# A change to a kernel

A Trainium2 kernel in raw Bass. Each change is traced through the code before it is run; then its result is given, and at the end why.

## The inputs

From the reference program:

~~~python
kernel_name = 'mk_early_fusion_embed_d4_tok_img768_r4_b00562'
~~~

The reference program's inputs, by name, type and shape:

~~~text
x: float32 [16, 3, 84, 84]
x_txt: int32 [16, 77]
L0_tok_conv_w: float32 [192, 3, 16, 16]
L0_tok_conv_b: float32 [192]
L0_tok_pos_table: float32 [1024, 192]
L0_txt_token_embeddings: float32 [50257, 192]
L0_attn_position_embeds: float32 [511, 192]
L0_attn_Wq: float32 [4, 48, 192]
L0_attn_Wk: float32 [4, 48, 192]
L0_attn_bk: float32 [768]
L0_attn_Wv: float32 [4, 48, 48]
L0_attn_bv: float32 [192]
L0_attn_r_kernel: float32 [192, 12, 64]
L0_attn_r_w_bias: float32 [12, 64]
L0_attn_r_r_bias: float32 [12, 64]
L0_attn_Wo: float32 [192, 192]
L0_attn_bo: float32 [192]
L0_attn_gamma: float32 [192]
L0_attn_beta: float32 [192]
L0_ffn_slots: float32 [64, 192]
L0_ffn_scale: float32 [64]
L0_ffn_fc1_weight: float32 [64, 192, 768]
L0_ffn_fc1_bias: float32 [64, 768]
L0_ffn_fc2_weight: float32 [64, 768, 192]
L0_ffn_fc2_bias: float32 [64, 192]
L0_ffn_norm_weight: float32 [192]
L1_attn_ln1_g: float32 [192]
L1_attn_ln1_b: float32 [192]
L1_attn_in_proj_w: float32 [192, 768]
L1_attn_conv_w: float32 [384, 4]
L1_attn_conv_b: float32 [384]
L1_attn_out_proj_w: float32 [384, 192]
L1_attn_ln2_g: float32 [192]
L1_attn_ln2_b: float32 [192]
L1_attn_qkv_w: float32 [192, 576]
L1_attn_qkv_b: float32 [576]
L1_attn_attn_proj_w: float32 [192, 192]
L1_attn_attn_proj_b: float32 [192]
L1_attn_ln3_g: float32 [192]
L1_attn_ln3_b: float32 [192]
L1_attn_ffn1_w: float32 [192, 768]
L1_attn_ffn1_b: float32 [768]
L1_attn_ffn2_w: float32 [768, 192]
L1_attn_ffn2_b: float32 [192]
L1_ffn_router_w: float32 [8, 192]
L1_ffn_w1: float32 [8, 512, 192]
L1_ffn_w2: float32 [8, 192, 512]
L2_attn_w_q: float32 [192, 768]
L2_attn_w_k: float32 [192, 768]
L2_attn_w_v: float32 [192, 768]
L2_attn_w_o: float32 [768, 192]
L2_attn_b_o: float32 [192]
L2_ffn_in_weight: float32 [768, 192]
L2_ffn_in_bias: float32 [768]
L2_ffn_out_weight: float32 [768, 192]
L3_attn_W_qkv: float32 [192, 576]
L3_attn_b_qkv: float32 [576]
L3_ffn_router_w: float32 [8, 192]
L3_ffn_w1: float32 [8, 192, 768]
L3_ffn_b1: float32 [8, 768]
L3_ffn_w2: float32 [8, 768, 192]
L3_ffn_b2: float32 [8, 192]
~~~

## The kernel

This version passes the check below. Parts that the changes do not touch are left out, as marked.

~~~python
from contextlib import ExitStack, contextmanager
import numpy as np
import concourse.bass as bass
from concourse import mybir
F32 = mybir.dt.float32
I32 = mybir.dt.int32
ACT = mybir.ActivationFunctionType
ALU = mybir.AluOpType
AX = mybir.AxisListType
NB = 16
T = 102
NPATCH = 25
D = 192
KD = 96
GB = 4
NG = NB // GB
TG = GB * T
HEADS = 12
HPU = 3
UPB = HEADS // HPU
TU = HPU * T
FF = 768
FT = FF // 128
NSLOT = 64
NE = 8
I1 = 512
INNER = 384
CT3 = INNER // 128
KCONV = 4
RING = 4
NREL = 2 * T - 1
VOCAB = 50257
KP = 768
EPS = 1e-5
POS_PAIRS = ((0, 1), (3, 4), (2, 6), (5, 9), (7, 8), (10, 11))
MARKS = tuple(range(8))
# ... lines 37 to 39 left out
SBANKS, TBANKS, OBANKS, XBANKS, FBANKS = (0, 1), (2, 3), (4, 5), (6, 7), (2, 3, 6, 7)
class Count:
    def __init__(self, who, notes):
        self.who, self.notes = who, notes
        self.total, self.turn, self.per = {}, {}, {}
        self.i = None
        self.loops = 0
        self.turns_of_banks = {}
    def now(self, name):
        n = self.total.get(name, 0) + self.turn.get(name, 0)
        per = self.per.get(name, 0)
        return n + self.i * per if self.i is not None and per else n
    def one(self, name, by=1):
        self.turn[name] = self.turn.get(name, 0) + by
        return by
    def take(self, name, by=1):
        self.one(name, by)
        return self.now(name)
    def bank(self, banks):
        n = self.turns_of_banks.get(banks, 0)
        self.turns_of_banks[banks] = n + 1
        return banks[n % len(banks)]
    def first_banks(self):
        self.turns_of_banks = {}
    def _settle(self, times):
        for name, n in self.turn.items():
            self.total[name] = self.total.get(name, 0) + n * times
        self.turn, self.per, self.turns_of_banks = {}, {}, {}
        self.i = None
    @contextmanager
    def loop(self, engine, times):
        self._settle(1)
        key = (self.who, self.loops)
        self.loops += 1
        self.per = dict(self.notes.get(key, {}))
        with engine.Fori(0, times) as i:
            self.i = i
            yield i
            self.notes[key] = dict(self.turn)
        self._settle(times)
def build(nc, t, out, scratch, flat, notes):
    ctx = ExitStack()
    with ctx:
        def sb(name, shape, dt=F32):
            return ctx.enter_context(nc.sbuf_tensor(name, shape, dt))
        sem = {}
        def signal(*names):
            for name in names:
                sem[name] = ctx.enter_context(nc.semaphore(name))
        H = sb("H", [T, NB, D])
        XN = sb("XN", [T, GB, D])
        X1 = sb("X1", [T, GB, D])
        XT = sb("XT", [KD, 2, TG])
        QT = sb("QT", [128, 6, TG])
        KT = sb("KT", [128, 6, TG])
        PB = [sb(f"PB{j}", [T, 4, T]) for j in range(2)]
        PT = [sb(f"PT{j}", [T, 4, T]) for j in range(2)]
        V = sb("V", [T, GB * HEADS * 65])
        ON = [sb(f"ON{j}", [T, FF]) for j in range(2)]
        OT = [sb(f"OT{j}", [128, 6, T]) for j in range(2)]
        HT = sb("HT", [128, FT, TG])
        W1B = [sb(f"W1_{r}", [KD + 1, 2, FF]) for r in range(RING)]
        W1 = [w[0:KD] for w in W1B]
        W2 = [sb(f"W2_{r}", [128, FT, D]) for r in range(RING)]
        SLOTS = sb("SLOTS", [128, 2 * 2 * NSLOT * NB + NB * T])
        YT = SLOTS[0:KD, 0:2048].rearrange("p (k s b) -> p k s b", k=2, s=NSLOT)
        Y2T = SLOTS[0:KD, 2048:4096].rearrange("p (k s b) -> p k s b", k=2, s=NSLOT)
        XA = SLOTS[0:T, 0:NB * D].rearrange("p (b d) -> p b d", b=NB)
        CT = SLOTS[0:NSLOT, 4096:4096 + NB * T].rearrange("p (b t) -> p b t", b=NB)
        per_slot = lambda buf: buf[:].rearrange("p h t -> p (h t)")[:, 0:GB * NSLOT].rearrange(
            "p (b s) -> p b s", b=GB)
        LG4, CW, DW = per_slot(PT[0]), per_slot(PB[1]), per_slot(PT[1])
        DP = PB[0][0:NSLOT, :, :]
        Y2 = [ON[j][0:NSLOT, 0:D] for j in range(2)]
        flat_of = lambda buf, parts, c0, c1: buf[0:parts].rearrange("p k t -> p (k t)")[:, c0:c1]
        XS = flat_of(KT, KD + 1, 0, 2 * 128).rearrange("p (k s b) -> p k s b", k=2, s=RING)
        HR = flat_of(QT, 128, 0, FF)
        YR = flat_of(QT, 128, FF, FF + D)
        HS = HT[:, :, 0:128]
        SL, SL2 = ON[0][0:NSLOT, D:2 * D], ON[1][0:NSLOT, D:2 * D]
        ident = sb("ident", [128, 128])
        ones = sb("ones", [128, 128])
        marked = sb("marked", [1, 8])
        amarked = sb("amarked", [1, 8])
        expo = sb("expo", [128, 2, GB])
        ST = sb("ST", [T, GB, 6])
        MV = sb("MV", [T, GB, 2])
        VE = sb("VE", [T, GB])
        RS = sb("RS", [T, GB])
        MX = sb("MX", [T, GB])
        SM = sb("SM", [T, GB])
        RC = sb("RC", [T, GB])
        TS = sb("TS", [T, GB])
        IDS = sb("IDS", [T, NB], I32)
        LG = sb("LG", [T, NB, NE])
        E1 = [QT[0:T, j, 0:NB * NE].rearrange("p (b e) -> p b e", b=NB) for j in range(6)]
        E2 = [sb(f"E2_{j}", [T, NB]) for j in range(3)]
        RUN = sb("RUN", [T, NE])
        ORDER = sb("ORDER", [T, NB, NE])
        WT8 = KT[0:NE, 0:4, :].rearrange("p k (b t) -> p (k b) t", b=4)
        AREA = sb("AREA", [128, 13620])
        def area():
            at = [0]
            def piece(parts, *shape):
                n = int(np.prod(shape))
                ap = AREA[0:parts, at[0]:at[0] + n]
                at[0] += n
                assert at[0] <= 13620
                if len(shape) == 2:
                    ap = ap.rearrange("p (a b) -> p a b", a=shape[0])
                elif len(shape) == 3:
                    ap = ap.rearrange("p (a b c) -> p a b c", a=shape[0], b=shape[1])
                return ap
            return piece
# ... lines 154 to 159 left out
        QR = a0(128, 6, TG)
        PR = a0(T, HEADS, NREL)
        POS = [a0(T, HEADS, T) for _ in range(2)]
# ... lines 163 to 170 left out
        XALL = a1(KD, 2, NB * T)
# ... lines 172 to 187 left out
        rt3, bb1, bb2 = a2(KD, 2, NE), a2(128, NE, FT), a2(NE, D)
        psum = [ctx.enter_context(nc.psum_tensor(f"bank{k}", [128, 512], F32)) for k in range(8)]
# ... lines 190 to 193 left out
        signal("patches_loaded", "ids_loaded", "words_loaded", "w0_loaded", "w1_loaded", "w2_loaded",
# ... lines 195 to 199 left out
               "xn_ready", "xn_taken",
               "xt_ready",
               "xt_copied",
               "scores_ready",
               "probs_in", "probs_ready",
               "exp_ready",
               "pr_ready", "pr_stored", "pos_loaded0", "pos_loaded1", "pos_used",
               "conv_ready", "gate_ready", "gated",
               "slot_in", "yt_ready", "slot_rows",
               "attn0_done", "attn1_done",
               "router_ready", "out_ready", "out_stored")
        block = ctx.enter_context(nc.Block())
        def head(buf, h, per_tile, dk, cols):
            unit, j = h // HPU, h % HPU
            p = (unit % per_tile) * (128 // per_tile)
            return buf[p:p + dk, (unit // per_tile) * HPU + j, cols]
        def cols(bb):
            return slice(bb * T, (bb + 1) * T)
        UNITS = GB * UPB
        STEPS = UNITS + 4
        def last_of(step):
            return step // UPB if 0 <= step < UNITS and step % UPB == UPB - 1 else None
        @block.sync
        def _(sp):
            at = Count("sp", notes)
            def load(dst, src, name):
                sp.dma_start(dst, src).then_inc(sem[name], at.one(name, 16))
# ... lines 227 to 245 left out
            for dst, name in ((SL, "slots"), (slS, "slot_scale"), (nw0, "norm_weight"), (fb2, "fc2_bias"), (rt1, "router1")):
                load(dst if name == "slots" else dst[:], t[name], "slots_loaded")
            def fill_w1(r, w1, rounds=1):
                sp.wait_ge(sem[f"w1_used{r}"], at.now(f"w1_used{r}"))
                at.one(f"w1_used{r}", rounds)
                sp.dma_start(W1B[r][0:w1.shape[0], :, 0:w1.shape[2]], w1).then_inc(sem[f"w1_loaded{r}"], 16)
            def fill_w2(r, w2):
                sp.wait_ge(sem[f"w2_used{r}"], at.now(f"w2_used{r}"))
                at.one(f"w2_used{r}")
                sp.dma_start(W2[r][:, 0:w2.shape[1], :], w2).then_inc(sem[f"w2_loaded{r}"], 16)
            def fill(r, w1, w2):
                fill_w1(r, w1, NG)
                fill_w2(r, w2)
            def fill_slots(first):
                for r in range(RING):
                    fill_w1(r, t["fc1"][bass.ds(first + r, 1)].rearrange("o p k f -> (o p) k f"))
                for r in range(RING):
                    fill_w2(r, t["fc2"][bass.ds(first + r, 1)].rearrange("o p k f -> (o p) k f"))
            fill_slots(0)
            with at.loop(sp, NG) as g:
                for bb in range(GB):
                    here = scratch[bass.ds(g * GB + bb, 1)].rearrange("o t n -> (o t) n")
                    sp.wait_ge(sem["pr_ready"], at.take("pr_ready"))
                    sp.dma_start(here, PR.rearrange("p h n -> p (h n)")
                                 ).then_inc(sem["pr_stored"], at.one("pr_stored", 16))
                    sp.wait_ge(sem["pr_stored"], at.now("pr_stored"))
                    if bb < 2:
                        sp.wait_ge(sem["pos_used"], at.now("pos_used"))
                    else:
                        sp.wait_ge(sem["pos_used"], at.take("pos_used"))
# ... lines 276 to 281 left out
            def load_area(pieces, name):
                for dst, src, p in pieces:
                    load(dst, t[src].rearrange("(k p) n -> p k n", p=p) if p else t[src], name)
# ... lines 285 to 297 left out
                    sp.wait_ge(sem["attn1_done"], 1)
# ... lines 299 to 311 left out
        def _(pool):
            at = Count("pool", notes)
            def step(ins):
                ins.then_inc(sem["pool_step"], at.one("pool_step"))
                pool.wait_ge(sem["pool_step"], at.now("pool_step"))
# ... lines 317 to 336 left out
            def power(half, rows=T, width=GB):
                pool.wait_ge(sem["power_in"], at.take("power_in"))
                pool.tensor_tensor(RS[0:rows, 0:width], VE[0:rows, 0:width], expo[0:rows, half, 0:width],
                                   ALU.pow).then_inc(sem["power_out"], at.one("power_out"))
            power(1, NSLOT, 1)
            def powers(n):
                for _ in range(n):
                    power(0)
# ... lines 345 to 357 left out
            with at.loop(pool, NSLOT // RING) as j:
                for r in range(RING):
                    pool.wait_ge(sem[f"w1_used{r}"], at.now(f"w1_used{r}"))
                    at.one(f"w1_used{r}")
                pool.tensor_copy(XS[0:KD, :, :, 0:NB], YT[:, :, bass.ds(j * RING, RING), :]
                                 ).then_inc(sem["slot_rows"], at.one("slot_rows"))
            step(pool.memset(wqk1, 0.0))
            pool.wait_ge(sem["w1_loaded"], 16 * W1_LOADS)
            for k in range(2):
                for q in range(2):
# ... lines 368 to 371 left out
            def gate():
                for c in range(CT3):
                    pool.wait_ge(sem["gate_ready"], at.take("gate_ready"))
                    pool.tensor_tensor(QT[:, c, :], HT[:, c, :], HT[:, 3 + c, :], ALU.mult
                                       ).then_inc(sem["gated"], at.one("gated"))
            powers(2)
            with at.loop(pool, NG - 1):
                powers(2)
                gate()
            powers(1)
            gate()
            with at.loop(pool, 2 * NG - 1):
                powers(1)
            def router_copies():
                def copy(g):
                    pool.wait_ge(sem["xt_ready"], at.take("xt_ready"))
                    pool.tensor_copy(XALL[:, :, bass.ds(g * TG, TG)], XT[:]
                                     ).then_inc(sem["xt_copied"], at.one("xt_copied"))
                powers(1)
                with at.loop(pool, NG - 1) as g:
                    powers(1)
                    copy(g)
                copy(NG - 1)
            router_copies()
            pool.memset(V[:], 1.0).then_inc(sem["constants_ready"], 1)
            with at.loop(pool, 3 * NG):
                powers(1)
            router_copies()
        @block.vector
        def _(dve):
            at = Count("dve", notes)
            at.one("yt_ready")
            tt, ts, stt = dve.tensor_tensor, dve.tensor_scalar, dve.scalar_tensor_tensor
            def step(ins):
                ins.then_inc(sem["vector_step"], at.one("vector_step"))
                dve.wait_ge(sem["vector_step"], at.now("vector_step"))
            def give(ins, name):
                ins.then_inc(sem[name], at.one(name))
            def full(k):
                dve.wait_ge(sem[f"bank_full{k}"], at.take(f"bank_full{k}"))
                return psum[k]
            def mark(name):
                n = at.bank(MARKS)
                give(dve.memset(marked[:, n:n + 1], 0.0), name)
            def free(ins, k):
                ins.then_inc(sem[f"bank_free{k}"], at.one(f"bank_free{k}"))
                dve.wait_ge(sem[f"bank_free{k}"], at.now(f"bank_free{k}"))
            def power(ins):
                give(ins, "power_in")
                dve.wait_ge(sem["power_out"], at.take("power_out"))
            def wide(ap, n):
                return ap.unsqueeze(2).to_broadcast([ap.shape[0], ap.shape[1], n])
            def layernorm(src, dst, eps=EPS, name=None):
# ... lines 425 to 433 left out
                if name:
                    dve.wait_ge(sem["xn_taken"], at.now(name))
                for bb in range(GB):
                    last = ts(dst(bb), src(bb), MV[:, bb, 0:1], RS[:, bb:bb + 1], ALU.subtract, ALU.mult)
                if name:
                    give(last, name)
                    dve.wait_ge(sem[name], at.now(name))
                else:
                    step(last)
            xn = lambda bb: XN[:, bb, :]
            x1 = lambda bb: X1[:, bb, :]
            def group(buf, g):
                return buf[:, bass.ds(g * GB, GB), :]
            def spread(v):
                return v.unsqueeze(1).to_broadcast([T, GB, D])
            def in_turns(prepare, consume, then):
                with at.loop(dve, NG - 1) as g:
                    prepare(g + 1)
                    consume(g)
                then()
                consume(NG - 1)
                at.first_banks()
            def a_of(g):
                return lambda bb: XA[:, bass.ds(g * GB + bb, 1), :].rearrange("p o d -> p (o d)")
            def h_of(g):
                return lambda bb: H[:, bass.ds(g * GB + bb, 1), :].rearrange("p o d -> p (o d)")
# ... lines 460 to 478 left out
            def norm_unit(n, dv):
                bb, unit = n // UPB, n % UPB
                k = at.bank(OBANKS)
                o = full(k)[0:T, 0:HPU * (dv + 1)].rearrange("p (h d) -> p h d", h=HPU)
                step(dve.reciprocal(RC[:, 0:HPU], o[:, :, dv]))
                on = ON[bb % 2][:, 0:HEADS * dv].rearrange("p (h d) -> p h d", d=dv)
                free(tt(on[:, HPU * unit:HPU * unit + HPU, :], o[:, :, 0:dv], wide(RC[:, 0:HPU], dv), ALU.mult), k)
            def attention(dv, pos, finish):
                for s in range(STEPS):
                    if s < UNITS:
                        softmax_unit(s, pos)
                    if 0 <= s - 2 < UNITS:
                        norm_unit(s - 2, dv)
                    if last_of(s - 4) is not None:
                        bb = last_of(s - 4)
                        k = at.bank(OBANKS)
                        finish(bb, full(k)[0:T, 0:D], k)
# ... lines 496 to 509 left out
            def pairs(consume):
                for first in range(0, GB, 2):
                    k = at.bank(OBANKS)
                    o = full(k)
                    last = None
                    for bb in (first, first + 1):
                        last = consume(bb, o[0:T, (bb - first) * D:(bb - first + 1) * D])
                    free(last, k)
# ... lines 518 to 538 left out
            def prepare_a0(g):
                layernorm(h_of(g), xn, name="xn_ready")
                step(tt(group(XA, g), XN[:], spread(bo0), ALU.add))
            def attend_0(g):
                values(V, 16, bv0)
                attention(16, True, lambda bb, o, k: free(tt(a_of(g)(bb), o, a_of(g)(bb), ALU.add), k))
                layernorm(a_of(g), a_of(g), eps=1e-9)
                step(tt(group(XA, g), group(XA, g), spread(gamma0), ALU.mult))
                step(tt(group(XA, g), group(XA, g), spread(beta0), ALU.add))
                step(tt(group(H, g), group(H, g), group(XA, g), ALU.add))
# ... lines 549 to 611 left out
            def prepare_c1(g):
                layernorm(h_of(g), a_of(g))
                layernorm(a_of(g), xn, name="xn_ready")
# ... lines 615 to 627 left out
            def prepare_a1(g):
                layernorm(a_of(g), xn, name="xn_ready")
                step(tt(group(XA, g), group(XA, g), spread(bp1), ALU.add))
            def attend_1(g):
                values(V, 16, bv1)
                attention(16, False, lambda bb, o, k: free(tt(a_of(g)(bb), a_of(g)(bb), o, ALU.add), k))
            def prepare_f1(g):
                layernorm(a_of(g), xn, name="xn_ready")
                step(tt(group(XA, g), group(XA, g), spread(bf2), ALU.add))
            def mlp_1(g):
                pairs(lambda bb, o: tt(a_of(g)(bb), a_of(g)(bb), o, ALU.add))
                step(tt(group(H, g), group(H, g), group(XA, g), ALU.add))
            def prepare_h(g):
                layernorm(h_of(g), xn, name="xn_ready")
# ... lines 642 to 646 left out
            def logits(g):
                k = at.bank(OBANKS)
                o = full(k)[0:T, 0:GB * NE].rearrange("p (b e) -> p b e", b=GB)
                free(dve.tensor_copy(LG[:, bass.ds(g * GB, GB), :], o), k)
            def probabilities():
                step(dve.tensor_reduce(E2[0][:], LG[:], AX.X, ALU.max))
                give(tt(E1[0], LG[:], wide(E2[0][:], NE), ALU.subtract), "probs_in")
                dve.wait_ge(sem["exp_ready"], at.take("exp_ready"))
                step(dve.tensor_reduce(E2[0][:], E1[0], AX.X, ALU.add))
                step(dve.reciprocal(E2[1][:], E2[0][:]))
                step(tt(E1[0], E1[0], wide(E2[1][:], NE), ALU.mult))
            def best_two():
                step(dve.tensor_copy(E1[2], E1[0]))
                for n in range(2):
                    step(dve.tensor_reduce(E2[0][:], E1[2], AX.X, ALU.max))
                    step(tt(E1[3], E1[2], wide(E2[0][:], NE), ALU.is_equal))
                    step(tt(E1[3], E1[3], ORDER[:], ALU.mult))
                    step(dve.tensor_reduce(E2[1][:], E1[3], AX.X, ALU.max))
                    step(tt(E1[4 + n], ORDER[:], wide(E2[1][:], NE), ALU.is_equal))
                    if n == 0:
                        step(stt(E1[2], E1[4], -2.0, E1[2], ALU.mult, ALU.add))
                step(tt(E1[4], E1[4], E1[5], ALU.add))
                step(tt(E1[1], E1[0], E1[4], ALU.mult))
            def share():
                step(dve.tensor_reduce(E2[0][:], E1[1], AX.X, ALU.add))
                step(dve.reciprocal(E2[1][:], E2[0][:]))
                step(tt(E1[1], E1[1], wide(E2[1][:], NE), ALU.mult))
            def experts():
                for e in range(NE):
                    with at.loop(dve, NG) as g:
                        for bb0 in range(0, GB, 2):
                            k = at.bank(OBANKS)
                            o = full(k)
                            for j in range(2):
                                w = E1[1][:, bass.ds(g * GB + bb0 + j, 1), e]
                                hh = h_of(g)(bb0 + j)
                                last = stt(hh, o[0:T, j * D:(j + 1) * D], w, hh, ALU.mult, ALU.add)
                            free(last, k)
                    mark(f"w2_used{e % RING}")
            in_turns(prepare_h, logits, lambda: None)
            probabilities()
            mark("router_ready")
            best_two()
            k = at.bank(OBANKS)
            o = full(k)[0:T, 0:NB * NE].rearrange("p (b e) -> p e b", e=NE)
            free(dve.tensor_reduce(RUN[:], o, AX.X, ALU.add), k)
            step(ts(RUN[:], RUN[:], -1.0, 1.0 - 0.9, ALU.add, ALU.mult))
            step(ts(RUN[:], RUN[:], 1.0, 0.01, ALU.add, ALU.add))
            step(dve.reciprocal(RUN[:], RUN[:]))
            step(tt(E1[1], E1[1], RUN[:].unsqueeze(1).to_broadcast([T, NB, NE]), ALU.mult))
            share()
            experts()
            dve.wait_ge(sem["w2_loaded"], 16 * W2_LOADS)
            dve.wait_ge(sem["constants_ready"], 2)
            def prepare_a2(g):
                layernorm(h_of(g), xn, name="xn_ready")
                step(tt(group(H, g), group(H, g), spread(bo2), ALU.add))
            def attend_2(g):
                values(V, 64, None)
                attention(64, False, lambda bb, o, k: free(tt(h_of(g)(bb), h_of(g)(bb), o, ALU.add), k))
            def mlp_2(g):
                pairs(lambda bb, o: tt(h_of(g)(bb), h_of(g)(bb), o, ALU.add))
# ... lines 709 to 725 left out
            in_turns(prepare_h, logits, lambda: None)
            probabilities()
            best_two()
            share()
            mark("router_ready")
            for first in range(0, NB, 2):
                k = at.bank(OBANKS)
                o = full(k)[0:T, 0:2 * D].rearrange("p (b d) -> p b d", b=2)
                free(tt(H[:, first:first + 2, :], H[:, first:first + 2, :], o, ALU.add), k)
            experts()
            for _ in range(NG):
                mark("out_ready")
        @block.scalar
        def _(act):
            at = Count("act", notes)
            activation = act.activation
            def give(ins, name):
                ins.then_inc(sem[name], at.one(name))
            def full(k):
                act.wait_ge(sem[f"bank_full{k}"], at.take(f"bank_full{k}"))
                return psum[k]
            def free(ins, k):
                give(ins, f"bank_free{k}")
            def mark(name):
                n = at.bank(MARKS)
                give(activation(amarked[:, n:n + 1], ident[0:1, 0:1], ACT.Copy), name)
            def turned(dst, scale=None, bias=None):
                for part in range(2):
                    k = at.bank(XBANKS)
                    src = full(k)[0:KD, 0:TG]
                    if scale is None:
                        free(activation(dst[:, part, :], src, ACT.Copy), k)
                    else:
                        free(activation(dst[:, part, :], src, ACT.Identity, scale=scale[:, part:part + 1],
                                        bias=bias[:, part:part + 1]), k)
            def hidden(tiles, func, bias, src_ready=None):
                for m in range(tiles):
                    k = at.bank(FBANKS)
                    src = full(k)[:, 0:TG]
                    free(activation(HT[:, m, :], src, func, bias=0.0 if bias is None else bias(m)), k)
            def exponentials(buf, scale=1.0, name="probs_ready"):
                act.wait_ge(sem["probs_in"], at.take("probs_in"))
                give(activation(buf, buf, ACT.Exp, scale=scale), name)
            def attention(dv, scale, pos=None):
                for s in range(STEPS):
                    if s < UNITS:
                        exponentials(PB[s % 2][:, 0:HPU, :], scale)
                    if 0 <= s - 1 < UNITS:
                        k = at.bank(TBANKS)
                        src = full(k)[0:T, 0:TU].rearrange("p (h t) -> p h t", h=HPU)
# ... lines 776 to 787 left out
            act.sem_inc(sem["yt_ready"], 1)
            act.wait_ge(sem["constants_ready"], 1)
            k = at.bank(XBANKS)
            src = full(k)[0:KD, 0:2 * NSLOT].rearrange("p (k s) -> p k s", k=2)
            free(activation(slT[:], src, ACT.Copy), k)
            act.wait_ge(sem["w0_loaded"], W0_LOADS)
            for p in range(6):
                k = at.bank(TBANKS)
                free(activation(RT[:, p, :], full(k)[:, 0:NREL], ACT.Copy), k)
            with at.loop(act, NG) as g:
# ... lines 798 to 806 left out
                def pos_rows():
                    act.wait_ge(sem["pr_stored"], at.now("pr_ready") * 16 + 16)
                    for h0, h1 in POS_PAIRS:
                        k = at.bank(XBANKS)
                        src = full(k)[0:T, 0:2 * NREL].rearrange("p (h n) -> p h n", h=2)
                        free(activation(PR[:, h0:h1 + 1:h1 - h0, 0:NREL], src, ACT.Copy), k)
                    mark("pr_ready")
# ... lines 814 to 835 left out
            for b in range(NB):
                k = at.bank(XBANKS)
                free(activation(Y2[b % 2], full(k)[0:NSLOT, 0:D], ACT.Copy), k)
            act.wait_ge(sem["w1_loaded"], 16 * W1_LOADS)
            act.wait_ge(sem["padded"], 1)
            with at.loop(act, NG) as g:
                turned(XT, g1[:, 0, :], b1[:, 0, :])
                for c in range(CT3):
                    k = at.bank(TBANKS)
                    free(activation(HT[:, 3 + c, :], full(k)[:, 0:TG], ACT.Silu), k)
                    act.wait_ge(sem["conv_ready"], at.take("conv_ready"))
                    give(activation(HT[:, c, :], HT[:, c, :], ACT.Silu), "gate_ready")
            with at.loop(act, NG) as g:
                turned(XT, g1[:, 1, :], b1[:, 1, :])
                for dst in range(6):
                    k = at.bank(XBANKS)
                    free(activation((QT, KT)[dst // 3][:, dst % 3, :], full(k)[:, 0:TG], ACT.Identity,
                                    bias=bqk1[:, dst:dst + 1]), k)
                attention(16, 0.25)
            with at.loop(act, NG) as g:
                turned(XT, g1[:, 2, :], b1[:, 2, :])
                hidden(FT, ACT.Gelu, lambda m: bf1[:, m:m + 1])
            def router_inputs():
                with at.loop(act, NG) as g:
                    turned(XT)
                    mark("xt_ready")
            router_inputs()
            exponentials(E1[0], name="exp_ready")
            for e in range(NE):
                with at.loop(act, NG) as g:
                    hidden(I1 // 128, ACT.Silu, None)
            act.wait_ge(sem["w2_loaded"], 16 * W2_LOADS)
            with at.loop(act, NG) as g:
                turned(XT)
                for buf in (QT, KT):
                    for p in range(6):
                        k = at.bank(XBANKS)
                        free(activation(buf[:, p, :], full(k)[:, 0:TG], ACT.Copy), k)
                attention(64, 0.125)
            with at.loop(act, NG) as g:
# ... lines 876 to 882 left out
                                    bias=bqk3[:, dst:dst + 1]), k)
            router_inputs()
            exponentials(E1[0], name="exp_ready")
            for first in range(0, NB, 4):
                k = at.bank(TBANKS)
                src = full(k)[0:NE, 0:TG].rearrange("p (b t) -> p b t", b=4)
                free(activation(WT8[:, first:first + 4, :], src, ACT.Copy), k)
            for e in range(NE):
                with at.loop(act, NG) as g:
                    hidden(FT, ACT.Gelu, lambda m: bb1[:, e, m:m + 1])
        @block.tensor
        def _(pe):
            at = Count("pe", notes)
            def claim(banks):
                k = at.bank(banks)
                pe.wait_ge(sem[f"bank_free{k}"], at.now(f"bank_full{k}") + 1)
                return k, psum[k]
            def filled(ins, k):
                ins.then_inc(sem[f"bank_full{k}"], at.one(f"bank_full{k}"))
                return k, at.now(f"bank_full{k}")
            def moved(*fillings):
                for k, n in fillings:
                    pe.wait_ge(sem[f"bank_free{k}"], n + 1)
            def product(dst, pieces):
                for n, (lhsT, rhs) in enumerate(pieces):
                    last = pe.matmul(dst, lhsT, rhs, start=n == 0, stop=n == len(pieces) - 1)
                    if n == 0 and len(pieces) > 1:
                        say_taken(last)
                return last
            fresh = []
            def say_taken(ins):
                if fresh:
                    fresh.clear()
                    ins.then_inc(sem["xn_taken"], 1)
            def turn_group(src):
                out = []
                for part in range(2):
                    k, p = claim(XBANKS)
                    for bb in range(GB):
                        last = pe.transpose(p[0:KD, cols(bb)], src[:, bb, part * KD:(part + 1) * KD],
                                            ident[0:T, 0:T])
                    out.append(filled(last, k))
                return out
            def xt():
                pe.wait_ge(sem["xn_ready"], at.take("xn_ready"))
                moved(*turn_group(XN))
                fresh.append(True)
            def two(w, n0, n1, x=XT):
                return [(w[:, part, n0:n1], x[:, part, :]) for part in range(2)]
            def token_rows(x, bb, w, n0=0, n1=D):
                return [(x[:, part, cols(bb)], w[:, part, n0:n1]) for part in range(w.shape[1])]
            def pairs(pieces):
                out = []
                for first in range(0, GB, 2):
                    k, p = claim(OBANKS)
                    for bb in (first, first + 1):
                        last = product(p[0:T, (bb - first) * D:(bb - first + 1) * D], pieces(bb))
                    out.append(filled(last, k))
                return out
            def mlp(tiles, w1, x, w2, w1_used=None):
                tokens = []
                for m in range(tiles):
                    k, p = claim(FBANKS)
                    last = product(p[:, 0:TG], [(w1[:, part, m * 128:(m + 1) * 128], x(part)) for part in range(2)])
                    tokens.append(filled(last, k))
                for first in range(0, GB, 2):
                    k, p = claim(OBANKS)
                    for bb in (first, first + 1):
                        for m in range(tiles):
                            if bb == 0:
                                moved(tokens[m])
                            last = pe.matmul(p[0:T, (bb - first) * D:(bb - first + 1) * D], HT[:, m, cols(bb)],
                                             w2[:, m, 0:D], start=m == 0, stop=m == tiles - 1)
                            if bb == 0 and m == 0 and w1_used:
                                last.then_inc(sem[w1_used], at.one(w1_used))
                    filled(last, k)
            def attention(dk, per_tile, dv, wo, pos=None):
# ... lines 960 to 1049 left out
                def pos(bb):
                    for pair in POS_PAIRS:
                        k, p = claim(XBANKS)
                        for j, h in enumerate(pair):
                            last = pe.matmul(p[0:T, j * NREL:(j + 1) * NREL], head(QR, h, 2, 64, cols(bb)),
                                             head(RT, h, 2, 64, slice(0, NREL)), start=True, stop=True)
                        filled(last, k)
# ... lines 1057 to 1093 left out
            def slots_product(o, n, piece, used=None):
                for m in range(n):
                    for r in range(RING):
                        last = pe.matmul(o[32 * r:32 * r + 32, :], *piece(r, m), start=m == 0, stop=m == n - 1)
                        if used and m == n - 1 and r < RING - 1:
                            last.then_inc(sem[f"{used}{r}"], at.one(f"{used}{r}"))
                return last
            with at.loop(pe, NSLOT // RING) as j:
# ... lines 1102 to 1112 left out
                for half in range(2):
                    k, p = claim(SBANKS)
                    for f in range(3):
                        last = pe.transpose(p[:, f * 128:(f + 1) * 128],
                                            HR[:, (3 * half + f) * 128:(3 * half + f + 1) * 128], ident[:])
                        if f < RING // 2:
                            last.then_inc(sem[f"w1_used{2 * half + f}"], at.one(f"w1_used{2 * half + f}"))
                    turned.append(filled(last, k))
                for r in range(RING):
                    pe.wait_ge(sem[f"w2_loaded{r}"], at.take(f"w2_loaded{r}", 16))
                moved(*turned)
                k, p = claim(OBANKS)
# ... lines 1125 to 1127 left out
                for part in range(2):
                    last = pe.transpose(p[0:KD, part * 128:(part + 1) * 128], YR[:, part * KD:(part + 1) * KD],
                                        ident[:])
                    if part == 0:
                        last.then_inc(sem[f"w2_used{RING - 1}"], at.one(f"w2_used{RING - 1}"))
                y_moved = filled(last, k)
            pe.wait_ge(sem[f"bank_free{y_moved[0]}"], at.now(f"bank_full{y_moved[0]}") + 1)
            y2 = {}
            for s in range(NB + 1):
# ... lines 1137 to 1142 left out
                if s >= 1:
# ... lines 1144 to 1150 left out
                    if b % 2:
                        filled(last, kk)
            pe.wait_ge(sem["w1_loaded"], 16 * W1_LOADS)
            pe.wait_ge(sem["padded"], 1)
            with at.loop(pe, NG) as g:
# ... lines 1156 to 1174 left out
                mlp(FT, wf1, lambda part: XT[:, part, :], wf2)
            def router_inputs(w):
                with at.loop(pe, NG) as g:
                    xt()
                    k, p = claim(OBANKS)
                    for bb in range(GB):
                        last = product(p[0:T, bb * NE:(bb + 1) * NE], token_rows(XT, bb, w, 0, NE))
                    filled(last, k)
                    pe.wait_ge(sem["xt_copied"], at.take("xt_copied"))
            def experts(tiles):
                for e in range(NE):
                    r = e % RING
                    pe.wait_ge(sem[f"w1_loaded{r}"], at.take(f"w1_loaded{r}", 16))
                    pe.wait_ge(sem[f"w2_loaded{r}"], at.take(f"w2_loaded{r}", 16))
                    with at.loop(pe, NG) as g:
                        mlp(tiles, W1[r], lambda part: XALL[:, part, bass.ds(g * TG, TG)], W2[r], f"w1_used{r}")
            router_inputs(rt1)
            pe.wait_ge(sem["router_ready"], at.take("router_ready"))
            k, p = claim(OBANKS)
            filled(pe.matmul(p[0:T, 0:NB * NE], ones[0:T, 0:T], E1[0].rearrange("p b e -> p (b e)"),
                             start=True, stop=True), k)
            experts(I1 // 128)
            pe.wait_ge(sem["w2_loaded"], 16 * W2_LOADS)
            with at.loop(pe, NG) as g:
                xt()
# ... lines 1200 to 1298 left out
def program(nc, shapes, notes):
    t = {name: nc.dram_tensor(f"in_{name}", shape, dt, kind="ExternalInput").ap()
         for name, (shape, dt) in shapes.items()}
    out = nc.dram_tensor("out_h", (T, NB, D), F32, kind="ExternalOutput").ap()
    row = HEADS * NREL
    scratch = nc.dram_tensor("pos_scratch", (NB, T, row), F32, kind="Internal").ap()
    flat = scratch.rearrange("b t n -> (b t n)")
    build(nc, t, out, scratch, flat, notes)
def kernel(**inputs):
    import concourse.bacc as _bacc
    from concourse.bass_utils import run_bass_kernel_spmd as _run
    t = laid_out(inputs)
    shapes = {k: (v.shape, mybir.dt.from_np(v.dtype)) for k, v in t.items()}
    notes = {}
    program(_bacc.Bacc("TRN2", target_bir_lowering=False, num_devices=1), shapes, notes)
    nc = _bacc.Bacc("TRN2", target_bir_lowering=False, num_devices=1)
    program(nc, shapes, notes)
    r = _run(nc, [{f"in_{k}": v for k, v in t.items()}], core_ids=[0])
    return np.ascontiguousarray(r.results[0]["out_h"].transpose(1, 0, 2))
~~~

## The check

Each version is built for the chip and then run in the instruction-level simulator with its race detector on. The run must end, and the outputs must be finite and agree with the reference within bounds. A version can fail by a data race, a semaphore race, a deadlock, NaN or inf, wrong values, a read of memory that it has not written, or a refusal by the build. The simulator fills memory that was never written with NaN and refuses most reads of bytes that still belong to an earlier tile.

## Change 1, to the kernel above

~~~diff
--- before.py
+++ after.py
@@ -3,6 +3,7 @@
 import concourse.bass as bass
 from concourse import mybir
 F32 = mybir.dt.float32
+F32R = mybir.dt.float32r
 I32 = mybir.dt.int32
 ACT = mybir.ActivationFunctionType
 ALU = mybir.AluOpType
@@ -86,22 +87,28 @@
         def signal(*names):
             for name in names:
                 sem[name] = ctx.enter_context(nc.semaphore(name))
+        shapes = {"KT": [128, 6, TG],
+                  "V": [T, GB * HEADS * 65],
+                  "HT": [128, FT, TG],
+                  **{f"W1_{r}": [KD + 1, 2, FF] for r in range(RING)},
+                  **{f"W2_{r}": [128, FT, D] for r in range(RING)},
+                  "SLOTS": [128, 2 * 2 * NSLOT * NB + NB * T],
+                  "AREA": [128, 13620]}
+        with ExitStack() as first:
+            whole = {name: first.enter_context(nc.sbuf_tensor(name, shape, F32)) for name, shape in shapes.items()}
+        rounded = {name: sb(f"{name}_R", shape, F32R) for name, shape in shapes.items()}
+        KT, V, HT, SLOTS, AREA = (whole[n] for n in ("KT", "V", "HT", "SLOTS", "AREA"))
+        W1B, W2 = ([whole[f"W{n}_{r}"] for r in range(RING)] for n in (1, 2))
         H = sb("H", [T, NB, D])
         XN = sb("XN", [T, GB, D])
         X1 = sb("X1", [T, GB, D])
         XT = sb("XT", [KD, 2, TG])
         QT = sb("QT", [128, 6, TG])
-        KT = sb("KT", [128, 6, TG])
         PB = [sb(f"PB{j}", [T, 4, T]) for j in range(2)]
         PT = [sb(f"PT{j}", [T, 4, T]) for j in range(2)]
-        V = sb("V", [T, GB * HEADS * 65])
         ON = [sb(f"ON{j}", [T, FF]) for j in range(2)]
         OT = [sb(f"OT{j}", [128, 6, T]) for j in range(2)]
-        HT = sb("HT", [128, FT, TG])
-        W1B = [sb(f"W1_{r}", [KD + 1, 2, FF]) for r in range(RING)]
         W1 = [w[0:KD] for w in W1B]
-        W2 = [sb(f"W2_{r}", [128, FT, D]) for r in range(RING)]
-        SLOTS = sb("SLOTS", [128, 2 * 2 * NSLOT * NB + NB * T])
         YT = SLOTS[0:KD, 0:2048].rearrange("p (k s b) -> p k s b", k=2, s=NSLOT)
         Y2T = SLOTS[0:KD, 2048:4096].rearrange("p (k s b) -> p k s b", k=2, s=NSLOT)
         XA = SLOTS[0:T, 0:NB * D].rearrange("p (b d) -> p b d", b=NB)
@@ -116,6 +123,19 @@
         HR = flat_of(QT, 128, 0, FF)
         YR = flat_of(QT, 128, FF, FF + D)
         HS = HT[:, :, 0:128]
+        def twice(name, view):
+            return view(whole[name]), view(rounded[name])
+        by_k = lambda ap: ap.rearrange("p (k t) -> p k t", k=2)
+        XALL_H, XALL_HR = twice("SLOTS", lambda b: by_k(b[0:KD, 0:2 * NB * T]))
+        XALL_LR = by_k(rounded["AREA"][0:KD, 0:2 * NB * T])
+        HT_H, HT_HR = twice("KT", lambda b: b)
+        HT_LR = rounded["HT"]
+        W1_H, W1_HR = zip(*[twice("V", lambda b: by_k(b[0:KD, j * 2 * FF:(j + 1) * 2 * FF])) for j in range(2)])
+        W1_LR = [rounded[f"W1_{r}"][0:KD] for r in range(RING)]
+        after = 2 * NB * T
+        W2_H, W2_HR = zip(*[twice("SLOTS", lambda b: b[:, after + j * FT * D:after + (j + 1) * FT * D].rearrange(
+            "p (f d) -> p f d", f=FT)) for j in range(2)])
+        W2_LR = [rounded[f"W2_{r}"] for r in range(RING)]
         SL, SL2 = ON[0][0:NSLOT, D:2 * D], ON[1][0:NSLOT, D:2 * D]
         ident = sb("ident", [128, 128])
         ones = sb("ones", [128, 128])
@@ -137,7 +157,6 @@
         RUN = sb("RUN", [T, NE])
         ORDER = sb("ORDER", [T, NB, NE])
         WT8 = KT[0:NE, 0:4, :].rearrange("p k (b t) -> p (k b) t", b=4)
-        AREA = sb("AREA", [128, 13620])
         def area():
             at = [0]
             def piece(parts, *shape):
@@ -206,6 +225,8 @@
                "pr_ready", "pr_stored", "pos_loaded0", "pos_loaded1", "pos_used",
                "conv_ready", "gate_ready", "gated",
                "slot_in", "yt_ready", "slot_rows",
+               "w1_split", "w2_split",
+               "hidden_ready", "hidden_split",
                "attn0_done", "attn1_done",
                "router_ready", "out_ready", "out_stored")
         block = ctx.enter_context(nc.Block())
@@ -385,18 +406,43 @@
             def router_copies():
                 def copy(g):
                     pool.wait_ge(sem["xt_ready"], at.take("xt_ready"))
-                    pool.tensor_copy(XALL[:, :, bass.ds(g * TG, TG)], XT[:]
-                                     ).then_inc(sem["xt_copied"], at.one("xt_copied"))
+                    here = (slice(None), slice(None), bass.ds(g * TG, TG))
+                    pool.tensor_tensor(XALL_LR[here], XT[:], XALL_HR[here], ALU.subtract
+                                       ).then_inc(sem["xt_copied"], at.one("xt_copied"))
                 powers(1)
                 with at.loop(pool, NG - 1) as g:
                     powers(1)
                     copy(g)
                 copy(NG - 1)
+            def split_weights(w1_cols, tiles):
+                def used(e):
+                    pool.wait_ge(sem[f"w1_used{e % RING}"], at.take(f"w1_used{e % RING}", NG))
+                    pool.wait_ge(sem[f"w2_used{e % RING}"], at.take(f"w2_used{e % RING}"))
+                for e in range(NE):
+                    r = e % RING
+                    if e >= 2:
+                        used(e - 2)
+                    c, f = (slice(None), slice(None), slice(0, w1_cols)), (slice(None), slice(0, tiles))
+                    for src, high, high_r, low_r, name in (
+                            (W1[r][c], W1_H[e % 2][c], W1_HR[e % 2][c], W1_LR[r][c], "w1"),
+                            (W2[r][f], W2_H[e % 2][f], W2_HR[e % 2][f], W2_LR[r][f], "w2")):
+                        pool.wait_ge(sem[f"{name}_loaded{r}"], at.take(f"{name}_loaded{r}", 16))
+                        step(pool.tensor_copy(high_r, src))
+                        pool.tensor_tensor(low_r, src, high_r, ALU.subtract
+                                           ).then_inc(sem[f"{name}_split"], at.one(f"{name}_split"))
+                used(NE - 2)
+                used(NE - 1)
+            for r in range(RING):
+                for name in ("w1_loaded", "w2_loaded"):
+                    at.one(f"{name}{r}", 16 * (NSLOT // RING))
+                at.one(f"w2_used{r}", NSLOT // RING)
             router_copies()
+            split_weights(I1, I1 // 128)
             pool.memset(V[:], 1.0).then_inc(sem["constants_ready"], 1)
             with at.loop(pool, 3 * NG):
                 powers(1)
             router_copies()
+            split_weights(FF, FT)
         @block.vector
         def _(dve):
             at = Count("dve", notes)
@@ -671,9 +717,12 @@
                 step(dve.tensor_reduce(E2[0][:], E1[1], AX.X, ALU.add))
                 step(dve.reciprocal(E2[1][:], E2[0][:]))
                 step(tt(E1[1], E1[1], wide(E2[1][:], NE), ALU.mult))
-            def experts():
+            def experts(tiles):
                 for e in range(NE):
                     with at.loop(dve, NG) as g:
+                        for m in range(tiles):
+                            dve.wait_ge(sem["hidden_ready"], at.take("hidden_ready"))
+                            give(tt(HT_LR[:, m, :], HT[:, m, :], HT_HR[:, m, :], ALU.subtract), "hidden_split")
                         for bb0 in range(0, GB, 2):
                             k = at.bank(OBANKS)
                             o = full(k)
@@ -695,7 +744,7 @@
             step(dve.reciprocal(RUN[:], RUN[:]))
             step(tt(E1[1], E1[1], RUN[:].unsqueeze(1).to_broadcast([T, NB, NE]), ALU.mult))
             share()
-            experts()
+            experts(I1 // 128)
             dve.wait_ge(sem["w2_loaded"], 16 * W2_LOADS)
             dve.wait_ge(sem["constants_ready"], 2)
             def prepare_a2(g):
@@ -732,7 +781,7 @@
                 k = at.bank(OBANKS)
                 o = full(k)[0:T, 0:2 * D].rearrange("p (b d) -> p b d", b=2)
                 free(tt(H[:, first:first + 2, :], H[:, first:first + 2, :], o, ALU.add), k)
-            experts()
+            experts(FT)
             for _ in range(NG):
                 mark("out_ready")
         @block.scalar
@@ -763,6 +812,18 @@
                     k = at.bank(FBANKS)
                     src = full(k)[:, 0:TG]
                     free(activation(HT[:, m, :], src, func, bias=0.0 if bias is None else bias(m)), k)
+            def hidden_parts(tiles, func, bias):
+                def high(m, k, n):
+                    act.wait_ge(sem[f"bank_free{k}"], n)
+                    give(activation(HT_HR[:, m, :], HT[:, m, :], ACT.Copy), "hidden_ready")
+                last = None
+                for m in range(tiles):
+                    k = at.bank(FBANKS)
+                    free(activation(HT[:, m, :], full(k)[:, 0:TG], func, bias=0.0 if bias is None else bias(m)), k)
+                    if last:
+                        high(*last)
+                    last = m, k, at.now(f"bank_free{k}") + 1
+                high(*last)
             def exponentials(buf, scale=1.0, name="probs_ready"):
                 act.wait_ge(sem["probs_in"], at.take("probs_in"))
                 give(activation(buf, buf, ACT.Exp, scale=scale), name)
@@ -857,13 +918,18 @@
                 hidden(FT, ACT.Gelu, lambda m: bf1[:, m:m + 1])
             def router_inputs():
                 with at.loop(act, NG) as g:
-                    turned(XT)
+                    for part in range(2):
+                        k = at.bank(XBANKS)
+                        src = full(k)[0:KD, 0:TG]
+                        activation(XT[:, part, :], src, ACT.Copy)
+                        free(activation(XALL_HR[:, part, bass.ds(g * TG, TG)], src, ACT.Copy), k)
                     mark("xt_ready")
+            act.wait_ge(sem["attn1_done"], 1)
             router_inputs()
             exponentials(E1[0], name="exp_ready")
             for e in range(NE):
                 with at.loop(act, NG) as g:
-                    hidden(I1 // 128, ACT.Silu, None)
+                    hidden_parts(I1 // 128, ACT.Silu, None)
             act.wait_ge(sem["w2_loaded"], 16 * W2_LOADS)
             with at.loop(act, NG) as g:
                 turned(XT)
@@ -889,7 +955,7 @@
                 free(activation(WT8[:, first:first + 4, :], src, ACT.Copy), k)
             for e in range(NE):
                 with at.loop(act, NG) as g:
-                    hidden(FT, ACT.Gelu, lambda m: bb1[:, e, m:m + 1])
+                    hidden_parts(FT, ACT.Gelu, lambda m: bb1[:, e, m:m + 1])
         @block.tensor
         def _(pe):
             at = Count("pe", notes)
@@ -1181,13 +1247,38 @@
                         last = product(p[0:T, bb * NE:(bb + 1) * NE], token_rows(XT, bb, w, 0, NE))
                     filled(last, k)
                     pe.wait_ge(sem["xt_copied"], at.take("xt_copied"))
+            def by_parts(stationary, moving):
+                (s_high, s_low), (m_high, m_low) = stationary, moving
+                return [(s_high, m_high), (s_high, m_low), (s_low, m_high)]
             def experts(tiles):
                 for e in range(NE):
                     r = e % RING
-                    pe.wait_ge(sem[f"w1_loaded{r}"], at.take(f"w1_loaded{r}", 16))
-                    pe.wait_ge(sem[f"w2_loaded{r}"], at.take(f"w2_loaded{r}", 16))
+                    pe.wait_ge(sem["w1_split"], at.take("w1_split"))
+                    pe.wait_ge(sem["w2_split"], at.take("w2_split"))
                     with at.loop(pe, NG) as g:
-                        mlp(tiles, W1[r], lambda part: XALL[:, part, bass.ds(g * TG, TG)], W2[r], f"w1_used{r}")
+                        for m in range(tiles):
+                            k, p = claim(FBANKS)
+                            c = slice(m * 128, (m + 1) * 128)
+                            pieces = []
+                            for part in range(2):
+                                pieces += by_parts([w[:, part, c] for w in (W1_HR[e % 2], W1_LR[r])],
+                                                   [x[:, part, bass.ds(g * TG, TG)] for x in (XALL_HR, XALL_LR)])
+                            filled(product(p[:, 0:TG], pieces), k)
+                        for first in range(0, GB, 2):
+                            k, p = claim(OBANKS)
+                            for bb in (first, first + 1):
+                                o = p[0:T, (bb - first) * D:(bb - first + 1) * D]
+                                for m in range(tiles):
+                                    if bb == 0:
+                                        pe.wait_ge(sem["hidden_split"], at.take("hidden_split"))
+                                    for n, (lhsT, rhs) in enumerate(by_parts(
+                                            [h[:, m, cols(bb)] for h in (HT_HR, HT_LR)],
+                                            [w[:, m, :] for w in (W2_HR[e % 2], W2_LR[r])])):
+                                        last = pe.matmul(o, lhsT, rhs, start=m == 0 and n == 0,
+                                                         stop=m == tiles - 1 and n == 2)
+                                        if bb == 0 and m == 0 and n == 0:
+                                            last.then_inc(sem[f"w1_used{r}"], at.one(f"w1_used{r}"))
+                            filled(last, k)
             router_inputs(rt1)
             pe.wait_ge(sem["router_ready"], at.take("router_ready"))
             k, p = claim(OBANKS)
~~~

### Trace

1. The diff in order.
 - `F32R` is added.
 - `KT`, `V`, `HT`, `W1_*`, `W2_*`, `SLOTS` and `AREA` are allocated in a stack that closes. `*_R` tensors of the same shapes in F32R are then allocated.
 - Views: `XALL_HR` in SLOTS, `XALL_LR` in AREA, `HT_HR` in KT, `HT_LR` in HT, `W1_HR` in V, `W1_LR` in W1, `W2_HR` in SLOTS, `W2_LR` in W2.
 - Semaphores `w1_split`, `w2_split`, `hidden_ready` and `hidden_split` are added.
 - Pool: `router_copies` subtracts, and `split_weights` is added after each call.
 - DVE: `experts(tiles)` makes the low part of HT.
 - ACT: `hidden_parts`, two copies per part in `router_inputs`, and a wait on `attn1_done`.
 - PE: `experts` does three products per pair and waits on the splits.

2. Do the two sets of tensors share addresses? Both are entered in the same dict order with equal shapes and 4-byte dtypes, with nothing allocated between them, and the first set is released before the second is taken. Each `X_R` therefore lands on `X`, and later tensors follow the second set. Total space is unchanged.

3. Extents.
 - SLOTS holds 4096+1632 = 5728 words. XALL takes 2·16·102 = 3264, and two W2 pieces of 6·192 = 1152 end at 5568.
 - V holds 4·12·65 = 3120 words. Two W1 pieces of 2·768 = 1536 end at 3072, and V's 102 partitions cover 96.
 - KT and HT are both [128, 6, 408].
 All fit.

4. Does `XALL_LR` at AREA word 0 hit live weights? The old `XALL` came from `a1(KD, 2, NB * T)`, has the same 3264 words and was live in both router phases. Its offset rests on left-out lines, so this stays open without evidence of a fault.

5. Does `XALL_HR` overwrite live XA? XA is words 0:3072. With `in_turns`, `prepare_h(0)` may run before `mlp_1(3)`, if that is the unseen `then`. ACT's group 0 writes 0:408 and 1632:2040, while `mlp_1(3)` uses 2304:3072. Group 1 writes up to 2448, but `prepare_h(1)` follows `mlp_1(3)` on DVE, and `xn_ready` → PE → `bank_full` carries that order. `attn1_done` is an additional wait. Its mark is left out; if it came after the router it would hang, but nothing printed says so.

6. XT on ACT: `activation(XT...)` has no increment, and the following copy of the same bank frees it. The Trainium skill says the ScalarE queue is strict FIFO, and engine-attached increments fire on completion. The second copy follows the first, and the `mark` for `xt_ready` follows both. Pool reads XT and XALL_HR after `xt_ready`. PE takes `xt_copied` before the next group, so ACT cannot overwrite XT early.

7. Pool counts. In the slot phase each ring slot gets 64/4 = 16 loads, so `at.one(..., 16*16)` gives 256. Expert 0 waits for 272, and expert 4 for 288. `w2_used` starts at 16. `w1_used` was already counted once per trip in Pool's slot loop, giving 16. `used(0)` waits for 16+4 = 20 and 17. PE increments `w1_used` once per group (bb 0, m 0, n 0), four per expert; DVE marks `w2_used` once. The last `used(6)`, `used(7)` bring each ring slot to 24 and 18, and the second phase continues from there.

8. Are split weights overwritten early? At e=2 Pool reuses `W1_HR[0]` and `W2_HR[0]` after `w2_used0`, which DVE gives after the last output bank of expert 0. PE has then read all of it. `W1_LR[r]` is in place: `step(pool.tensor_copy(high_r, src))` completes before the subtraction. The refill of W1[r] waits for PE's four increments, the last after group 3's first-layer products. W2's refill waits for the DVE mark.

9. V was last read by attention. PE's matmuls complete in program order, and Pool starts the split after the fourth `xt_ready`, which depends on later PE work. `pool.memset(V[:], 1.0)` now follows `used(7)`, and DVE waits `constants_ready` ≥ 2 before the next values. No cycle: DVE's last mark precedes that wait, and no layernorm falls inside `experts`.

10. `hidden_parts`, tiles 4: banks 2,3,6,7. After activation m+1, `high(m)` waits for `bank_free{k}` ≥ ACT's count + 1. PE's claims and moves use the same primer of one, and ACT's `full` with its own count implies these banks' fillings are ACT's. Tiles 6 goes 2,3,6,7,2,3, with m=0's value stored before m=4's increment. The last tile is handled after the loop. So HT is complete before it is read back.

11. DVE: `hidden_ready` m follows completion of the HT_HR write and its read of HT, so the in-place subtraction is ordered. PE waits for `hidden_split` for each m at bb 0, with 4 or 6 waits per group matching the gives. Later bb values need none. Group g+1's ACT write of HT and HT_HR follows PE's new fill, which lies behind all second-layer matmuls of g.

12. Could this cycle? PE's m=4 claim needs bank 2 freed by m=0, which ACT does before any DVE action. DVE's output banks are freed within each group, after the hidden splits. No engine waits for a later action of its own.

13. WT8 lies in KT and HT_HR overwrites it in the second phase. Its reading matmuls (in left-out PE lines) serve the output banks DVE adds before `experts(FT)`, so they precede the expert fills that ACT waits for. E1 lies in QT, untouched.

14. Operands: both matmul inputs are F32R, each written under its F32R name by ACT, DVE or Pool. Pool touches only SBUF. Inputs on DVE start at partition 0. Moving widths are 408 and 192, within one bank. `start` occurs once per accumulation, and the two halves of an output bank are closed one after another.

15. Values: high·high + high·low + low·high loses only low·low and rounding of the low parts. The router logits still use F32 XT, so the first router's expert selection does not change.

16. No printed fault was found. The riskiest new access is the aliasing of XA by `XALL_HR`, closed by the `xn_ready` order and `act.wait_ge(sem["attn1_done"], 1)`. Remaining doubt lies in the unseen AREA offset, the place of the `attn1_done` mark and the builder's handling of released tensors. The forecast is a pass.

Verdict before the run: it passes the check (chance of passing: 77 in 100).

### Result

The version passed the check.

## Why change 1 passed

A near version failed with a data race:

~~~text
RaceCondition: Single-core race (core 0)
READ(HT) without proper synchronization with prior op WRITE(HT) which is Activation instruction #689, but this READ is only synchronized with Activation instructions through #688.
Prior Instruction I-6792 : ACT Activation wait:S[bank_full2]>=R[Activation_tmp_6789] out=[dt.float32@HT_set:[[2448, 128], [1, 408]]] in=[dt.float32@bank2_set:[[512, 128], [1, 408]], 0, 1, 0] func=ActivationFunctionType.Silu  update:S[bank_free2]++1
[cut]
~~~

From that version to this one:

~~~diff
--- before.py
+++ after.py
@@ -823,5 +823,5 @@
                     if last:
                         high(*last)
-                    last = m, k, at.now(f"bank_free{k}")
+                    last = m, k, at.now(f"bank_free{k}") + 1
                 high(*last)
             def exponentials(buf, scale=1.0, name="probs_ready"):
~~~

The place that could most easily break is ACT rereading `HT[:, m, :]`, which it wrote itself. `high` waits on `bank_free{k}` for the number stored in `last`. The code keeps these semaphores one ahead of the count of fills: `claim` waits for `at.now(f"bank_full{k}") + 1` and `moved` for `n + 1`. The increment that supplies this one is not printed.

ACT's `at.now(f"bank_free{k}")` counts only its own frees, so after the n-th free of a bank the semaphore stands at n + 1. With `+ 1`, the wait can be met only once the activation that wrote tile m has completed.

The near version waited for n, a value the previous free of that bank had already reached. Its message fits: the READ of HT is ordered through Activation #688, but the writer is #689. That is I-6792, a Silu from `bank2_set` that updates `bank_free2`. The reader is not named in full; it is likely the Copy in `high`. The activation of tile m+1 standing between them did not satisfy the detector.

The rule, that a wait on the engine's own compute increments which is to order the reread must demand the count reached by the increment of the writer, or of a later compute instruction of its engine, comes from the code and the message. The Trainium skill's ScalarE queue order speaks of FIFO and is no substitute for that wait.

On a chip. No chip run of this version is shown, and a pass in the simulator leaves that open.

The trace in hindsight. Step 10 decided it: it noted "the same primer of one" and the wait for ACT's count + 1, which is exactly the near version's difference. Step 16 nevertheless ranked the XA aliasing as riskiest. Recounted: `XALL_HR` with two W2 pieces ends at 5568 of 5728 words; W1 pieces end at 3072 of 3120; Pool's first waits are 272, 20 and 17, and the last of the first expert phase 24 and 18. The AREA offset (step 4), the `attn1_done` mark (step 5), the order of the previous phase's `then` (step 5) and the WT8 readers (step 13) rested on left-out lines. The pass settles that none of them fails the check, as it does the doubt about released tensors sharing addresses.

To carry over. When an engine waits on a semaphore to reread its own output, compare the awaited value with the value after the writer's increment, including any initial credit that other waits show as `+ 1`.
